# A change to a kernel

A Trainium2 kernel in raw Bass. Each change is traced through the code before it is run; then its result is given, and at the end why.

## The inputs

From the reference program:

~~~python
kernel_name = 'mk_conv_seq_d2_conv_nchw512_66f062'
~~~

The reference program's inputs, by name, type and shape:

~~~text
x: float32 [8, 512, 32, 32]
L0_conv_gn_w: float32 [512]
L0_conv_gn_b: float32 [512]
L0_conv_qkv_w: float32 [1536, 512]
L0_conv_qkv_b: float32 [1536]
L0_conv_proj_w: float32 [512, 512]
L0_conv_proj_b: float32 [512]
L1_conv_w_qkv: float32 [512, 1536]
L1_conv_b_qkv: float32 [1536]
L1_conv_w_proj: float32 [512, 512]
L1_conv_b_proj: float32 [512]
~~~

## The kernel

This version passes the check below. Parts that the changes do not touch are left out, as marked.

~~~python
from contextlib import ExitStack
import concourse.bass as bass
from concourse import mybir
F32 = mybir.dt.float32
F32R = mybir.dt.float32r
ALU = mybir.AluOpType
ACT = mybir.ActivationFunctionType
AX_X = mybir.AxisListType.X
P = 128
LAYERS = 2
HEADS = 8
BANK = 512
GROUPS = 32
# ... lines 14 to 20 stand in the diff
    between, after = [None] * SLOTS, [None] * SLOTS
    for u in range(SLOTS):
        if u % 4 == 3:
            between[u] = ("pv", 0, u // 4)
        if u % 4 == 0:
            between[u] = ("pv", 1, (u // 4 - 1) % 4)
    after[0], between[1] = ("vt", 0), ("vt", 1)
# ... lines 28 to 51 stand in the diff
    PAIRS = HEADS // 2
    D = C // HEADS
    SCALE = float(D) ** -0.5
    HALF = T // 2
    NC8 = T // P
    TURNS = LAYERS * IMAGES
    assert D == 64 and KC == 4 and PAIRS == 4 and HALF == BANK and NC8 * 2 == SLOTS
    with ExitStack() as ctx:
        def sb(name, shape, dt=F32):
# ... lines 61 to 72 stand in the diff
        klo = sb("k_lo", [P, 2, 2, T], F32R)
        vt = sb("v_channels", [P, T])
        vst = sb("v_pixels", [P, NC8, 4, D], F32R)
        probs = [sb(f"probs{i}", [P, T]) for i in range(4)]
        pt = [sb(f"probs_t{n}", [P, 2, NC8, 256], F32R) for n in ("hi", "lo")]
        o_half = sb("o_half", [P, 256])
        o_sum = sb("o_sum", [P, BANK])
        o_hi = sb("o_hi", [P, BANK], F32R)
# ... lines 81 to 83 left out
        bias = sb("bias", [P, LAYERS * PAIRS, 3])
        gnw = sb("gnw", [P, LAYERS, KC])
        gnb = sb("gnb", [P, LAYERS, KC])
# ... lines 87 to 93 stand in the diff
        cvar = sb("cvar", [P, KC])
        rstd = sb("rstd", [P, KC])
        power = sb("power", [P, KC])
        coef_a0 = sb("coef_a0", [P, KC])
        coef_a = sb("coef_a", [P, KC])
        coef_b = sb("coef_b", [P, KC])
# ... lines 100 to 102 left out
        ps_s = [ctx.enter_context(nc.psum_tensor(f"ps_scores{i}", [P, T], F32)) for i in range(2)]
        ps_t = ctx.enter_context(nc.psum_tensor("ps_transposed", [P, T], F32))
        ps_m = [ctx.enter_context(nc.psum_tensor(f"ps_small{i}", [P, BANK], F32)) for i in range(2)]
# ... lines 106 to 114 left out
        small_free = [sem(f"small_free{i}") for i in range(2)]
        to_act = sem("to_act")
        to_dve = sem("to_dve")
        hi_out = sem("hi_out")
        q_out = sem("q_out")
# ... lines 120 to 137 stand in the diff
        moments_ready = sem("moments_ready")
        var_ready = sem("var_ready")
        rstd_ready = sem("rstd_ready")
        coef_ready = sem("coef_ready")
        xn_ready = sem("xn_ready")
        x_hi = sem("x_hi")
        x_split = sem("x_split")
# ... lines 145 to 184 stand in the diff
                    for part in (HI, LO):
                        sp.dma_start(qst[part * D:part * D + D, par, h, :].bitcast(F32), nat[h * D:h * D + D, part, :].bitcast(F32)).then_inc(q_stacked, 16)
            def stack_k(par):
                sp.wait_ge(k_out, 1).then_inc(k_out, -1)
                for h in range(2):
# ... lines 190 to 244 stand in the diff
                h, qb = head_of(u), u // 2
                for half in range(2):
                    cols = slice(half * HALF, (half + 1) * HALF)
                    for n, k in enumerate((khi, klo)):
                        last = nc.tensor.matmul(ps_s[u % 2][:, cols], qst[:, par, h, qb * P:(qb + 1) * P], k[:, par, h, cols], start=n == 0, stop=n == 1)
                last.then_inc(scores_ready, 1)
            def transposes(u):
                pe.wait_ge(probs_ready, 1).then_inc(probs_ready, -1)
                for s in range(2):
                    pe.wait_ge(t_lo, 1).then_inc(t_lo, -1)
                    for c in range(4 * s, 4 * s + 4):
                        last = nc.tensor.transpose(ps_t[:, c * P:(c + 1) * P], probs[u % 4][:, c * P:(c + 1) * P], ident[:])
                    last.then_inc(t_ready, 1)
            def attend(key, h):
                out = start_small(key)
                for c in range(NC8):
                    for part in (HI, LO):
                        last = nc.tensor.matmul(out[:, 0:256], vst[:, c, 2 * h:2 * h + 2, :].rearrange("p a d -> p (a d)"), pt[part][:, h, c, :],
                                                start=c == 0 and part == HI, stop=c == NC8 - 1 and part == LO)
                last.then_inc(to_act, 1)
            def turn_v(key, half):
                out = start_small(key)
                for c in range(4):
                    last = nc.tensor.transpose(out[:, c * P:(c + 1) * P], vt[:, (4 * half + c) * P:(4 * half + c + 1) * P], ident[:])
                last.then_inc(to_act, 1)
# ... lines 270 to 276 stand in the diff
                out = start_small(key)
                nc.tensor.matmul(out[:, 0:2 * KC], averager[:], moments[:].rearrange("p c s -> p (c s)"), start=True, stop=True).then_inc(to_dve, 1)
            def group_var(key):
                pe.wait_ge(moments_ready, 1).then_inc(moments_ready, -1)
                out = start_small(key)
                nc.tensor.matmul(out[:, 0:KC], averager[:], cvar[:], start=True, stop=True).then_inc(to_dve, 1)
            def read_out(key):
                pe.wait_ge(small_free[bank[key]], 1)
            def run(key):
                kind = key[1]
                if kind == "pv":
                    attend(key, key[2])
                elif kind == "vt":
# ... lines 290 to 316 stand in the diff
            with pe.Fori(0, TURNS):
                for p in range(PAIRS):
# ... lines 319 to 325 stand in the diff
                            read_out((p, "k", 1))
                            pe.sem_inc(k_out, 1)
# ... lines 328 to 337 stand in the diff
                        if u + 3 == SLOTS:
                            pe.wait_ge(k_stacked, 128).then_inc(k_stacked, -128)
                        scores((u + 3) % SLOTS, par if u + 3 < SLOTS else 1 - par)
# ... lines 341 to 344 left out
            read_out((0, "pv", 1, 3))
            pe.sem_inc(o_out, 1)
            for c in range(KC):
# ... lines 348 to 354 stand in the diff
                act.wait_ge(max_ready, 1).then_inc(max_ready, -1)
                nc.scalar.activation(probs[u % 4][:], ps_s[u % 2][:], ACT.Exp, bias=neg_max[:, u % 2:u % 2 + 1],
                                     accum_out=row_sum[:, u % 2:u % 2 + 1]).then_inc(exp_done, 1)
# ... lines 358 to 369 stand in the diff
                h, q = head_of(u), u // 2 % 2 * P
                for s in range(2):
                    act.wait_ge(t_ready, 1).then_inc(t_ready, -1)
                    nc.scalar.activation(pt[HI][:, h, 4 * s:4 * s + 4, q:q + P], ps_t[:, s * BANK:(s + 1) * BANK].rearrange("p (c q) -> p c q", q=P), ACT.Copy).then_inc(t_hi, 1)
            def run(p, item, bias_of):
# ... lines 375 to 385 left out
                elif kind == "v":
                    add_bias_v(p, where[0], bias_of(2))
            def add_bias_v(p, half, bias_ap):
# ... lines 389 to 416 stand in the diff
                layer = i // IMAGES
                layer_next = (i + 1) // IMAGES % LAYERS
                layer_last = (i + TURNS - 1) // IMAGES % LAYERS
                for p in range(PAIRS):
                    pair = layer * PAIRS + p + 1 if p < 3 else layer_next * PAIRS
                    def bias_of(j):
                        return bias[:, bass.ds(pair, 1), j:j + 1].rearrange("p o j -> p (o j)")
                    after_last = None
                    for u, (between, after) in enumerate(zip(*schedule(p))):
# ... lines 426 to 443 stand in the diff
        def _(dve):
            def own(instruction):
                instruction.then_inc(dve_own, 1)
                dve.wait_ge(dve_own, 1).then_inc(dve_own, -1)
# ... lines 448 to 450 left out
            def inverse(u):
                dve.wait_ge(exp_done, 1).then_inc(exp_done, -1)
                dve.sem_inc(scores_free, 1)
                nc.vector.reciprocal(row_inv[:, u % 4:u % 4 + 1], row_sum[:, u % 2:u % 2 + 1]).then_inc(inv_ready, 1)
            def rest_qk(p, name, half, bias_ap):
# ... lines 456 to 458 left out
                nc.vector.scalar_tensor_tensor(out=nat[:, LO, cols], in0=ps_m[n][:], scalar=bias_ap, in1=nat[:, HI, cols].bitcast(F32),
                                               op0=ALU.add, op1=ALU.subtract).then_inc(small_free[n], 1)
            def sum_halves(p, h, qt):
# ... lines 462 to 464 left out
                nc.vector.tensor_tensor(o_sum[rows, (qt % 2) * 256:(qt % 2 + 1) * 256], ps_m[n][rows, 0:256], o_half[rows, :], ALU.add).then_inc(small_free[n], 1)
            def add_projection(p, half, c):
                dve.wait_ge(to_dve, 1).then_inc(to_dve, -1)
                n = bank[(p, "proj", half, c)]
                cols = slice(half * HALF, (half + 1) * HALF)
# ... lines 470 to 510 stand in the diff
                nc.vector.tensor_tensor(vst[:, 4 * half:4 * half + 4, 1:3, :], ps_m[n][:].rearrange("p (c h d) -> p c h d", c=4, h=2),
                                        vst[:, 4 * half:4 * half + 4, 0:4:3, :].bitcast(F32), ALU.subtract).then_inc(small_free[n], 1)
            def rest_t(u):
                h, q = head_of(u), u // 2 % 2 * P
                for s in range(2):
                    dve.wait_ge(t_hi, 1).then_inc(t_hi, -1)
                    nc.vector.tensor_tensor(pt[LO][:, h, 4 * s:4 * s + 4, q:q + P], ps_t[:, s * BANK:(s + 1) * BANK].rearrange("p (c q) -> p c q", q=P),
                                            pt[HI][:, h, 4 * s:4 * s + 4, q:q + P].bitcast(F32), ALU.subtract).then_inc(t_lo, 1)
            def run(p, item, bias_of):
# ... lines 520 to 524 left out
                elif kind == "vt":
                    rest_v(p, where[0])
# ... lines 527 to 543 stand in the diff
            nc.vector.memset(gate[:, 1, 0:1], 0.0)
            nc.vector.memset(gate[:, 1, 1:2], 1.0)
# ... lines 546 to 551 left out
            own(nc.vector.tensor_scalar(obias[:, 0, :], obias[:, 0, :], oscale[:, 0:1], None, ALU.mult))
            for n in range(2):
# ... lines 554 to 582 stand in the diff
                for p in range(PAIRS):
                    pair = layer * PAIRS + p + 1 if p < 3 else layer_next * PAIRS
                    def bias_of(j):
# ... lines 586 to 606 stand in the diff
        @block.gpsimd
        def _(pool):
            def own(instruction):
                instruction.then_inc(pool_own, 1)
                pool.wait_ge(pool_own, 1).then_inc(pool_own, -1)
# ... lines 612 to 626 stand in the diff
            own(nc.gpsimd.memset(ident[:], 0.0))
            nc.gpsimd.affine_select(out=ident[:], in_=ident[:], compare_op=ALU.not_equal, fill=1.0, base=0,
                                    pattern=[[-1, P]], channel_multiplier=1).then_inc(const_ready, 1)
            per_group = C // GROUPS
            own(nc.gpsimd.memset(averager[:], 1.0 / per_group))
            by_group = averager[:].rearrange("p (g m) -> p g m", m=per_group)
            own(nc.gpsimd.affine_select(out=by_group, in_=by_group, compare_op=ALU.is_ge, fill=0.0, base=0,
# ... lines 634 to 656 stand in the diff
    import concourse.bacc as bacc
    from concourse.bass_utils import run_bass_kernel_spmd
    B, C, H, W = x.shape
# ... lines 660 to 673 left out
        "pb": np.stack([lay_channels(L0_conv_proj_b), lay_channels(L1_conv_b_proj)]),
    }
# ... lines 676 to 682 stand in the diff
~~~

## The check

Each version is built for the chip and then run in the instruction-level simulator with its race detector on. The run must end, and the outputs must be finite and agree with the reference within bounds. A version can fail by a data race, a semaphore race, a deadlock, NaN or inf, wrong values, a read of memory that it has not written, or a refusal by the build. The simulator fills memory that was never written with NaN and refuses most reads of bytes that still belong to an earlier tile. The race detector takes semaphore waits and drains, with what follows from them, as order. Queue order serves between TensorE's matmuls and transposes, except in the row-tile case below; on another engine it does not order a compute instruction's write after an earlier compute instruction's read, whatever the distance. It also counts as data races, when nothing orders them, two engines on one PSUM bank and 32-partition quadrant, reads included; two matmuls from different row tiles of one tiling mode into one bank and quadrant; and two Pool instructions in which different Q7 cores both read or both write the same 16 partitions, the cores being counted from each operand's start partition. A wait on an engine's compute instruction covers its earlier compute instructions. Most reads of SBUF or PSUM bytes last written under another tensor's name are refused, padding included.

## Change 1, to the kernel above

~~~diff
--- before.py
+++ after.py
@@ -14,7 +14,16 @@
 EPS = 1e-6
 HI, LO = 0, 1
 SLOTS = 16
+STATS_PAIR = 1
+MEAN_SLOT, VAR_SLOT = 9, 15
 NORM_PAIR = 2
+NORM_SLOT = 6
+X_SLOTS = [(2, 10, 0, 0), (2, 11, 0, 1), (2, 12, 0, 2), (2, 14, 0, 3),
+           (2, 15, 1, 0), (3, 0, 1, 1), (3, 3, 1, 2), (3, 4, 1, 3)]
+K_OUT_SLOT = 11
+O_OUT_SLOTS = (1, 9)
+ACC_OUT_SLOT = 4
+SPLIT_W = {"v": (3, 4), "o": (6, 7), "q": (10, 11), "k": (14, 15)}
 def head_of(u):
     return u % 2
 def schedule(p):
@@ -28,24 +37,16 @@
     for c in range(4):
         after[2 + c] = ("proj", 1, c)
         after[11 + c] = ("proj", 0, c)
-    if p < 3:
-        places = {2: ("q", 0), 5: ("q", 1), 6: ("v", 0), 9: ("k", 0), 10: ("k", 1), 14: ("v", 1)}
-    else:
-        places = {5: ("q", 0), 6: ("q", 1), 9: ("k", 0), 10: ("k", 1), 13: ("v", 0), 14: ("v", 1)}
-    for u, item in places.items():
+    for u, item in {2: ("q", 0), 5: ("q", 1), 6: ("v", 0), 9: ("k", 0), 10: ("k", 1), 14: ("v", 1)}.items():
         between[u] = item
-    if p == NORM_PAIR:
-        after[9], after[10] = ("mean",), ("var",)
+    if p == STATS_PAIR:
+        after[MEAN_SLOT], after[VAR_SLOT] = ("mean",), ("var",)
     return between, after
 def group_banks():
     order = [(p, *item) for p in range(4) for pair in zip(*schedule(p)) for item in pair if item]
     assert len(order) % 2 == 0
     return {key: n % 2 for n, key in enumerate(order)}
-def q_out_slot(p):
-    return 1 + schedule(p)[0].index(("q", 1))
-K_OUT_SLOT = 11
-O_OUT_SLOTS = (1, 9)
-ACC_OUT_SLOT = 6
+Q_OUT_SLOT = 1 + schedule(0)[0].index(("q", 1))
 def build(nc, x, w, b, gn, pb, y):
     IMAGES, C, T = x.shape
     KC = C // P
@@ -61,12 +62,11 @@
             return ctx.enter_context(nc.sbuf_tensor(name, shape, dt))
         def sem(name):
             return ctx.enter_context(nc.semaphore(name))
-        split_w = nc.dram_tensor("split_w", (LAYERS * PAIRS, P, 4, 2, 512), F32, kind="Internal").ap()
         xs = sb("xs", [P, 2, KC, T], F32R)
         raw = sb("raw", [P, KC, T])
         acc = sb("acc", [P, KC, T])
-        wt = [sb(f"w_{n}", [P, 2, KC, P], F32R) for n in "qkv"]
-        wp = sb("w_proj", [P, 2, KC, P], F32R)
+        wt = {n: sb(f"w_{n}", [P, 2, KC, P], F32R) for n in "qkvo"}
+        stage = sb("w_stage", [P, KC, P])
         nat = sb("nat", [P, 2, T], F32R)
         qst = sb("q_stack", [P, 2, 2, T], F32R)
         khi = sb("k_hi", [P, 2, 2, T], F32R)
@@ -87,7 +87,6 @@
         gate = sb("gate", [P, LAYERS, 2])
         oscale = sb("oscale", [P, LAYERS])
         obias = sb("obias", [P, LAYERS, KC])
-        zero = sb("zero", [P, 1])
         stats = sb("stats", [P, KC, 2, 6])
         moments = sb("moments", [P, KC, 2])
         gmean = sb("gmean", [P, KC])
@@ -120,18 +119,21 @@
         k_out = sem("k_out")
         q_stacked = sem("q_stacked")
         k_stacked = sem("k_stacked")
-        w_used = sem("w_used")
-        w_ready = [sem(f"w_ready_{n}") for n in "qkv"]
-        wp_used = sem("wp_used")
-        wp_ready = sem("wp_ready")
+        w_first = [sem(f"w_first{i}") for i in range(3)]
+        stage_ready = sem("stage_ready")
+        stage_used = sem("stage_used")
+        wq_hi = sem("wq_hi")
+        wq_lo = sem("wq_lo")
+        w_hi = sem("w_hi")
+        w_ready = {n: sem(f"w_ready_{n}") for n in "qkvo"}
         o_out = sem("o_out")
+        o_hi_done = sem("o_hi_done")
         o_split = sem("o_split")
-        o_hi_done = sem("o_hi_done")
-        acc_ready = sem("acc_ready")
+        acc_ready = [sem(f"acc_ready{c}") for c in range(KC)]
         acc_done = sem("acc_done")
         out_ready = sem("out_ready")
-        stored = sem("stored")
-        copied = sem("copied")
+        stored = [sem(f"stored{c}") for c in range(KC)]
+        raw_first = [sem(f"raw_first{c}") for c in range(KC)]
         raw_ready = sem("raw_ready")
         raw_used = sem("raw_used")
         dve_own = sem("dve_own")
@@ -145,40 +147,24 @@
         params = sem("params")
         const_ready = sem("const_ready")
         pool_own = sem("pool_own")
-        w_raw = [sem(f"w_raw{i}") for i in range(2)]
-        w_hi = sem("w_hi")
-        w_lo = sem("w_lo")
-        w_stored = sem("w_stored")
         bank = group_banks()
-        w_slots = [probs[0], probs[1], probs[2], probs[3]]
-        LP = LAYERS * PAIRS
-        def pt_flat(part, s):
-            return pt[part][:, s].rearrange("p c q -> p (c q)")
+        KINDS = "qkvo"
+        def first_w(t, kind):
+            at = acc[:, 2, 0:BANK] if kind == "v" else acc[:, t, KINDS.index(kind) * BANK:(KINDS.index(kind) + 1) * BANK]
+            return at.rearrange("p (k m) -> p k m", k=KC)
         block = ctx.enter_context(nc.Block())
         @block.sync
         def _(sp):
+            for c in range(KC):
+                sp.dma_start(raw[:, c, :], x[0, c * P:(c + 1) * P, :]).then_inc(raw_first[c], 16)
+            sp.dma_start(acc[:, 0, :], w[0, :, 0:2, :].rearrange("p s n -> p (s n)")).then_inc(w_first[0], 16)
+            sp.dma_start(acc[:, 2, 0:BANK], w[0, :, 2, :]).then_inc(w_first[1], 16)
             sp.dma_start(bias[:], b.rearrange("t p j -> p t j")).then_inc(params, 16)
             sp.dma_start(gnw[:, 0, :], gn[0]).then_inc(params, 16)
             sp.dma_start(gnb[:, 0, :], gn[1]).then_inc(params, 16)
             sp.dma_start(obias[:], pb.rearrange("l p c -> p l c")).then_inc(params, 16)
-            for t in range(2):
-                for h in range(2):
-                    sp.dma_start(probs[2 * t + h][:], w[t, :, 2 * h:2 * h + 2, :].rearrange("p s n -> p (s n)")).then_inc(w_raw[t], 16)
-            sp.dma_start(raw[:], x[0].rearrange("(c p) t -> p c t", p=P)).then_inc(raw_ready, 16)
-            for t in range(LP):
-                s = t % 2
-                sp.wait_ge(w_lo, 1).then_inc(w_lo, -1)
-                for part in (HI, LO):
-                    sp.dma_start(split_w[t, :, :, part, :], pt_flat(part, s).bitcast(F32).rearrange("p (s n) -> p s n", s=4)).then_inc(w_stored, 16)
-                if t + 2 < LP:
-                    for h in range(2):
-                        sp.dma_start(probs[2 * s + h][:], w[t + 2, :, 2 * h:2 * h + 2, :].rearrange("p s n -> p (s n)")).then_inc(w_raw[s], 16)
-                sp.wait_ge(w_stored, 32 * (t + 1))
-                if t == 0:
-                    for j in range(3):
-                        sp.dma_start(wt[j][:].bitcast(F32), split_w[0, :, j].rearrange("p a (k m) -> p a k m", k=KC)).then_inc(w_ready[j], 16)
-                    sp.dma_start(wp[:].bitcast(F32), split_w[0, :, 3].rearrange("p a (k m) -> p a k m", k=KC)).then_inc(wp_ready, 16)
-            sp.dma_start(y[0:IMAGES].rearrange("i (a c) t -> (i a) (c t)", a=16), x.rearrange("i (a c) t -> (i a) (c t)", a=16)).then_inc(copied, 16)
+            sp.dma_start(acc[:, 1, :], w[1, :, 0:2, :].rearrange("p s n -> p (s n)")).then_inc(w_first[2], 16)
+            sp.dma_start(stage[:].rearrange("p k m -> p (k m)"), w[1, :, 2, :]).then_inc(stage_ready, 16)
             def stack_q(par):
                 sp.wait_ge(q_out, 1).then_inc(q_out, -1)
                 for h in range(2):
@@ -190,55 +176,65 @@
                     for dst, part in ((khi, HI), (klo, LO)):
                         for up in range(2):
                             sp.dma_start(dst[up * D:up * D + D, par, h, :].bitcast(F32), nat[h * D:h * D + D, part, :].bitcast(F32)).then_inc(k_stacked, 16)
-            def load_w(j, t):
-                sp.wait_ge(w_used, 1).then_inc(w_used, -1)
-                sp.dma_start(wt[j][:].bitcast(F32), split_w[bass.ds(t, 1), :, j].rearrange("o p a (k m) -> (o p) a k m", k=KC)).then_inc(w_ready[j], 16)
-            stack_q(0)
-            load_w(0, 1)
-            stack_k(0)
-            load_w(1, 1)
-            load_w(2, 1)
-            def store_image(at):
-                for c in range(KC):
-                    sp.wait_ge(out_ready, 1).then_inc(out_ready, -1)
-                    sp.dma_start(y[bass.ds(at, 1), c * P:(c + 1) * P, :].rearrange("o p t -> (o p) t"), acc[:, c, :]).then_inc(stored, 16)
-                sp.wait_ge(stored, KC * 16).then_inc(stored, -KC * 16)
-            with sp.Fori(0, TURNS) as i:
-                layer = i // IMAGES
+            def stage_w(kind, t):
+                sp.wait_ge(stage_used, 1).then_inc(stage_used, -1)
+                sp.dma_start(stage[:].rearrange("p k m -> p (k m)"),
+                             w[bass.ds(t, 1), :, KINDS.index(kind), :].rearrange("o p n -> (o p) n")).then_inc(stage_ready, 16)
+            def store(c, at):
+                sp.wait_ge(out_ready, 1).then_inc(out_ready, -1)
+                sp.dma_start(y[bass.ds(at, 1), c * P:(c + 1) * P, :].rearrange("o p t -> (o p) t"), acc[:, c, :]).then_inc(stored[c], 16)
+            def is_stored(c):
+                sp.wait_ge(stored[c], 16).then_inc(stored[c], -16)
+            def turn(i, layer, source, this, following, next_one):
                 layer_next = (i + 1) // IMAGES % LAYERS
                 for p in range(PAIRS):
-                    sp.wait_ge(wp_used, 1).then_inc(wp_used, -1)
-                    sp.dma_start(wp[:].bitcast(F32), split_w[bass.ds(layer * PAIRS + p, 1), :, 3].rearrange("o p a (k m) -> (o p) a k m", k=KC)).then_inc(wp_ready, 16)
-                    if p == 1:
-                        sp.wait_ge(raw_used, KC).then_inc(raw_used, -KC)
-                        sp.dma_start(raw[:], y[bass.ds(i + 1 + (i + 1) // IMAGES, 1)].rearrange("o (c p) t -> p (o c) t", p=P)).then_inc(raw_ready, 16)
-                    after = layer * PAIRS + p + 2 if p < 2 else layer_next * PAIRS + p - 2
+                    g2 = layer * PAIRS + p + 2 if p < 2 else layer_next * PAIRS + p - 2
+                    if p == 0:
+                        sp.wait_ge(raw_used, 2 * KC).then_inc(raw_used, -2 * KC)
+                        sp.dma_start(raw[:], following[bass.ds(next_one, 1)].rearrange("o (c p) t -> p (o c) t", p=P)).then_inc(raw_ready, 16)
+                    stage_w("o", layer * PAIRS + p)
+                    if p == 0:
+                        store(0, i)
                     stack_q((p + 1) % 2)
-                    load_w(0, after)
                     if p == 0:
-                        store_image(i + IMAGES)
-                        sp.wait_ge(copied, 16)
-                        sp.dma_start(acc[:], y[bass.ds(i + layer, 1)].rearrange("o (c p) t -> p (o c) t", p=P)).then_inc(acc_ready, 16)
+                        for c in range(1, KC):
+                            store(c, i)
+                            is_stored(c - 1)
+                            sp.dma_start(acc[:, c - 1, :], source[bass.ds(this, 1), (c - 1) * P:c * P, :].rearrange("o p t -> (o p) t")).then_inc(acc_ready[c - 1], 16)
+                    stage_w("q", g2)
+                    if p == 0:
+                        is_stored(KC - 1)
+                        sp.dma_start(acc[:, KC - 1, :], source[bass.ds(this, 1), (KC - 1) * P:C, :].rearrange("o p t -> (o p) t")).then_inc(acc_ready[KC - 1], 16)
                     stack_k((p + 1) % 2)
-                    load_w(1, after)
-                    load_w(2, after)
-            store_image(TURNS + IMAGES)
-            for j in range(3):
-                sp.wait_ge(w_ready[j], 16)
+                    stage_w("k", g2)
+                    stage_w("v", g2)
+            stack_q(0)
+            stack_k(0)
+            with sp.Fori(0, IMAGES - 1) as i:
+                turn(i, 0, x, i, x, i + 1)
+            with sp.Fori(IMAGES - 1, IMAGES) as i:
+                turn(i, 0, x, i, y, i - IMAGES + 2)
+            with sp.Fori(IMAGES, TURNS) as i:
+                turn(i, 1, y, i - IMAGES + 1, y, (i + 1) % IMAGES + 1)
+            for c in range(KC):
+                store(c, TURNS)
+            for c in range(KC):
+                is_stored(c)
+            sp.wait_ge(stage_ready, 16)
         @block.tensor
         def _(pe):
             def start_small(key):
                 n = bank[key]
                 pe.wait_ge(small_free[n], 1).then_inc(small_free[n], -1)
                 return ps_m[n]
-            def project_in(j, key, half):
+            def project_in(kind, key, half):
                 if half == 0:
-                    pe.wait_ge(w_ready[j], 16).then_inc(w_ready[j], -16)
+                    pe.wait_ge(w_ready[kind], 1).then_inc(w_ready[kind], -1)
                 out = start_small(key)
                 cols = slice(half * HALF, (half + 1) * HALF)
                 terms = [(wl, xl, k) for k in range(KC) for wl, xl in ((HI, HI), (HI, LO), (LO, HI))]
                 for n, (wl, xl, k) in enumerate(terms):
-                    last = nc.tensor.matmul(out[:], wt[j][:, wl, k, :], xs[:, xl, k, cols], start=n == 0, stop=n == len(terms) - 1)
+                    last = nc.tensor.matmul(out[:], wt[kind][:, wl, k, :], xs[:, xl, k, cols], start=n == 0, stop=n == len(terms) - 1)
                 last.then_inc(to_act, 1)
             def scores(u, par):
                 pe.wait_ge(scores_free, 1).then_inc(scores_free, -1)
@@ -270,7 +266,7 @@
             def project_out(key, c):
                 out = start_small(key)
                 for n, (wl, o) in enumerate(((HI, o_hi), (HI, o_lo), (LO, o_hi))):
-                    last = nc.tensor.matmul(out[:], wp[:, wl, c, :], o[:], start=n == 0, stop=n == 2)
+                    last = nc.tensor.matmul(out[:], wt["o"][:, wl, c, :], o[:], start=n == 0, stop=n == 2)
                 last.then_inc(to_dve, 1)
             def group_mean(key):
                 pe.wait_ge(moments_ready, 1).then_inc(moments_ready, -1)
@@ -290,27 +286,27 @@
                     turn_v(key, key[2])
                 elif kind == "proj":
                     if key[2:] == (0, 0):
-                        pe.wait_ge(wp_ready, 16).then_inc(wp_ready, -16)
+                        pe.wait_ge(w_ready["o"], 1).then_inc(w_ready["o"], -1)
                     if key[3] == 0:
                         pe.wait_ge(o_split, 1).then_inc(o_split, -1)
                     project_out(key, key[3])
                 elif kind in "qkv":
-                    project_in("qkv".index(kind), key, key[2])
+                    project_in(kind, key, key[2])
                 elif kind == "mean":
                     group_mean(key)
                 elif kind == "var":
                     group_var(key)
-            pe.wait_ge(const_ready, 2)
-            group_mean((NORM_PAIR, "mean"))
-            group_var((NORM_PAIR, "var"))
-            pe.wait_ge(x_split, KC).then_inc(x_split, -KC)
+            pe.wait_ge(const_ready, 3)
+            group_mean((STATS_PAIR, "mean"))
+            group_var((STATS_PAIR, "var"))
             for kind, out in (("q", q_out), ("k", k_out), ("v", None)):
                 for half in range(2):
+                    if kind == "q":
+                        pe.wait_ge(x_split, KC).then_inc(x_split, -KC)
                     run((3, kind, half))
                 if out is not None:
                     read_out((3, kind, 1))
                     pe.sem_inc(out, 1)
-            pe.wait_ge(wp_ready, 16).then_inc(wp_ready, -16)
             pe.wait_ge(k_stacked, 128).then_inc(k_stacked, -128)
             for u in range(3):
                 scores(u, 0)
@@ -319,7 +315,7 @@
                     par = p % 2
                     for u, (between, after) in enumerate(zip(*schedule(p))):
                         transposes(u)
-                        if u == q_out_slot(p):
+                        if u == Q_OUT_SLOT:
                             read_out((p, "q", 1))
                             pe.sem_inc(q_out, 1)
                         if u == K_OUT_SLOT:
@@ -328,10 +324,11 @@
                         if u in O_OUT_SLOTS:
                             read_out((p, "pv", 1, 3 if u == O_OUT_SLOTS[0] else 1))
                             pe.sem_inc(o_out, 1)
-                        if p == 0 and u == ACC_OUT_SLOT:
-                            read_out((p, "proj", 1, 3))
+                        if p == 0 and ACC_OUT_SLOT <= u < ACC_OUT_SLOT + KC:
+                            if u == ACC_OUT_SLOT + KC - 1:
+                                read_out((p, "proj", 1, KC - 1))
                             pe.sem_inc(acc_done, 1)
-                        if p == PAIRS - 1 and u == 5:
+                        if p == PAIRS - 1 and between in (("q", 0), ("q", 1)):
                             pe.wait_ge(x_split, KC).then_inc(x_split, -KC)
                         if between:
                             run((p, *between))
@@ -348,7 +345,7 @@
                 run((0, "proj", 1, c))
             read_out((0, "proj", 1, 2))
             read_out((0, "proj", 1, 3))
-            pe.sem_inc(acc_done, 1)
+            pe.sem_inc(acc_done, KC)
         @block.scalar
         def _(act):
             def exps(u):
@@ -358,12 +355,11 @@
             def round_qk(p, name, half, bias_ap):
                 act.wait_ge(to_act, 1).then_inc(to_act, -1)
                 nc.scalar.activation(nat[:, HI, half * HALF:(half + 1) * HALF], ps_m[bank[(p, name, half)]][:], ACT.Identity, bias=bias_ap).then_inc(hi_out, 1)
-                if half == 1:
-                    act.sem_inc(w_used, 1)
             def round_v(p, half):
                 act.wait_ge(to_act, 1).then_inc(to_act, -1)
                 nc.scalar.activation(vst[:, 4 * half:4 * half + 4, 0:4:3, :], ps_m[bank[(p, "vt", half)]][:].rearrange("p (c h d) -> p c h d", c=4, h=2), ACT.Copy).then_inc(hi_out, 1)
             def finish(c, at):
+                act.wait_ge(acc_done, 1).then_inc(acc_done, -1)
                 nc.scalar.activation(acc[:, c, :], acc[:, c, :], ACT.Identity, bias=obias[:, bass.ds(at, 1), c:c + 1].rearrange("p o c -> p (o c)"),
                                      scale=oscale[:, bass.ds(at, 1)]).then_inc(out_ready, 1)
             def round_t(u):
@@ -389,28 +385,34 @@
                 act.wait_ge(to_act, 1).then_inc(to_act, -1)
                 n = bank[(p, "v", half)]
                 nc.scalar.activation(vt[:, half * HALF:(half + 1) * HALF], ps_m[n][:], ACT.Identity, bias=bias_ap).then_inc(small_free[n], 1)
-                if half == 1:
-                    act.sem_inc(w_used, 1)
             def far_half(p, h, qt):
                 act.wait_ge(to_act, 1).then_inc(to_act, -1)
                 nc.scalar.activation(o_half[h * D:(h + 1) * D, :], ps_m[bank[(p, "pv", h, qt)]][(1 - h) * D:(2 - h) * D, 0:256], ACT.Copy).then_inc(hi_out, 1)
             def normalise(c):
                 nc.scalar.activation(raw[:, c, :], raw[:, c, :], ACT.Identity, bias=coef_b[:, c:c + 1], scale=coef_a[:, c:c + 1]).then_inc(xn_ready, 1)
-            for t in range(LP):
-                act.wait_ge(w_raw[t % 2], 32 * (t // 2 + 1))
-                if t >= 2:
-                    act.wait_ge(w_stored, 32 * (t - 1))
-                flat = pt_flat(HI, t % 2)
-                nc.scalar.activation(flat[:, 0:512], probs[2 * (t % 2)][:, 0:512], ACT.Copy, scale=SCALE)
-                nc.scalar.activation(flat[:, 512:1024], probs[2 * (t % 2)][:, 512:1024], ACT.Copy)
-                nc.scalar.activation(flat[:, 1024:2048], probs[2 * (t % 2) + 1][:], ACT.Copy).then_inc(w_hi, 1)
+            def round_w(kind, source):
+                nc.scalar.activation(wt[kind][:, HI], source, ACT.Copy, scale=SCALE if kind == "q" else 1.0).then_inc(wq_hi if kind == "q" else w_hi, 1)
+            def round_staged(kind):
+                act.wait_ge(stage_ready, 16).then_inc(stage_ready, -16)
+                round_w(kind, stage[:])
+            def round_o():
+                act.wait_ge(o_out, 1).then_inc(o_out, -1)
+                nc.scalar.activation(o_hi[:], o_sum[:], ACT.Copy).then_inc(o_hi_done, 1)
+            act.wait_ge(w_first[0], 16)
+            round_w("q", first_w(0, "q"))
+            round_w("k", first_w(0, "k"))
+            act.wait_ge(w_first[1], 16)
+            round_w("v", first_w(0, "v"))
             act.wait_ge(coef_ready, 1).then_inc(coef_ready, -1)
             for c in range(KC):
                 normalise(c)
             for kind in "qkv":
                 for half in range(2):
                     run(3, (kind, half), lambda j: bias[:, 0, j:j + 1])
-            act.wait_ge(w_stored, 32 * LP)
+                if kind == "q":
+                    act.wait_ge(w_first[2], 16)
+                if kind != "v":
+                    round_w(kind, first_w(1, kind))
             exps(0)
             exps(1)
             with act.Fori(0, TURNS) as i:
@@ -426,18 +428,21 @@
                         run(p, after_last, bias_of)
                         round_t(u)
                         exps((u + 2) % SLOTS)
+                        if u in O_OUT_SLOTS:
+                            round_o()
                         run(p, between, bias_of)
                         after_last = after
                         if p == 0 and ACC_OUT_SLOT <= u < ACC_OUT_SLOT + KC:
-                            if u == ACC_OUT_SLOT:
-                                act.wait_ge(acc_done, 1).then_inc(acc_done, -1)
                             finish(u - ACC_OUT_SLOT, layer_last)
-                        if p == NORM_PAIR and u >= 12:
-                            if u == 12:
+                        for kind, (hi_slot, _) in SPLIT_W.items():
+                            if u == hi_slot:
+                                round_staged(kind)
+                        if p == NORM_PAIR and NORM_SLOT <= u < NORM_SLOT + KC:
+                            if u == NORM_SLOT:
                                 act.wait_ge(coef_ready, 1).then_inc(coef_ready, -1)
-                            normalise(u - 12)
+                            normalise(u - NORM_SLOT)
             far_half(0, 1, 3)
-            act.wait_ge(acc_done, 1).then_inc(acc_done, -1)
+            round_o()
             for c in range(KC):
                 finish(c, LAYERS - 1)
         @block.vector
@@ -470,41 +475,58 @@
                 nc.vector.tensor_tensor(acc[:, c, cols], ps_m[n][:], acc[:, c, cols], ALU.add).then_inc(small_free[n], 1)
             def channel_stats(n):
                 c, half = n // 2, n % 2
-                if n == 0:
-                    dve.wait_ge(raw_ready, 16).then_inc(raw_ready, -16)
-                own(nc.vector.bn_stats(stats[:, c, half, :], raw[:, c, half * HALF:(half + 1) * HALF]))
+                nc.vector.bn_stats(stats[:, c, half, :], raw[:, c, half * HALF:(half + 1) * HALF]).then_inc(dve_own, 1)
             def channel_moments():
+                dve.wait_ge(dve_own, 2 * KC).then_inc(dve_own, -2 * KC)
                 for c in range(KC):
                     last = nc.vector.bn_aggr(moments[:, c, :], stats[:, c])
                 last.then_inc(moments_ready, 1)
-            def group_means():
+            def last_step():
+                dve.wait_ge(dve_own, 1).then_inc(dve_own, -1)
+            def group_mean():
                 dve.wait_ge(to_dve, 1).then_inc(to_dve, -1)
-                n = bank[(NORM_PAIR, "mean")]
-                own(nc.vector.tensor_copy(gmean[:], ps_m[n][:, 0:2 * KC].rearrange("p (c s) -> p c s", s=2)[:, :, 0]))
-                dve.sem_inc(small_free[n], 1)
-                own(nc.vector.tensor_tensor(cvar[:], moments[:, :, 0], gmean[:], ALU.subtract))
-                own(nc.vector.tensor_tensor(cvar[:], cvar[:], cvar[:], ALU.mult))
+                nc.vector.tensor_copy(gmean[:], ps_m[bank[(STATS_PAIR, "mean")]][:, 0:2 * KC].rearrange("p (c s) -> p c s", s=2)[:, :, 0]).then_inc(dve_own, 1)
+            def deviation():
+                last_step()
+                dve.sem_inc(small_free[bank[(STATS_PAIR, "mean")]], 1)
+                nc.vector.tensor_tensor(cvar[:], moments[:, :, 0], gmean[:], ALU.subtract).then_inc(dve_own, 1)
+            def deviation_squared():
+                last_step()
+                nc.vector.tensor_tensor(cvar[:], cvar[:], cvar[:], ALU.mult).then_inc(dve_own, 1)
+            def channel_variance():
+                last_step()
                 nc.vector.tensor_tensor(cvar[:], cvar[:], moments[:, :, 1], ALU.add).then_inc(moments_ready, 1)
-            def group_vars():
+            def group_variance():
                 dve.wait_ge(to_dve, 1).then_inc(to_dve, -1)
-                n = bank[(NORM_PAIR, "var")]
-                own(nc.vector.tensor_scalar(rstd[:], ps_m[n][:, 0:KC], EPS, None, ALU.add))
-                dve.sem_inc(small_free[n], 1)
-                dve.sem_inc(var_ready, 1)
-            def coefficients(at):
+                n = bank[(STATS_PAIR, "var")]
+                nc.vector.tensor_scalar(rstd[:], ps_m[n][:, 0:KC], EPS, None, ALU.add).then_inc(var_ready, 1)
+            def coef_1(at):
                 dve.wait_ge(rstd_ready, 1).then_inc(rstd_ready, -1)
-                w_ap = gnw[:, bass.ds(at, 1), :].rearrange("p o c -> p (o c)")
-                b_ap = gnb[:, bass.ds(at, 1), :].rearrange("p o c -> p (o c)")
-                on = gate[:, bass.ds(at, 1), 0:1].rearrange("p o c -> p (o c)")
-                off = gate[:, bass.ds(at, 1), 1:2].rearrange("p o c -> p (o c)")
-                own(nc.vector.tensor_tensor(coef_a0[:], rstd[:], w_ap, ALU.mult))
-                own(nc.vector.tensor_tensor(coef_b[:], gmean[:], coef_a0[:], ALU.mult))
-                own(nc.vector.tensor_tensor(coef_b[:], b_ap, coef_b[:], ALU.subtract))
-                own(nc.vector.tensor_scalar(coef_b[:], coef_b[:], on, None, ALU.mult))
-                nc.vector.tensor_scalar(coef_a[:], coef_a0[:], on, off, ALU.mult, ALU.add).then_inc(coef_ready, 1)
-            def round_x(c):
-                dve.wait_ge(xn_ready, 1).then_inc(xn_ready, -1)
-                nc.vector.tensor_copy(xs[:, HI, c, :], raw[:, c, :]).then_inc(x_hi, 1)
+                dve.sem_inc(small_free[bank[(STATS_PAIR, "var")]], 1)
+                nc.vector.tensor_tensor(coef_a0[:], rstd[:], gnw[:, bass.ds(at, 1), :].rearrange("p o c -> p (o c)"), ALU.mult).then_inc(dve_own, 1)
+            def coef_2(at):
+                last_step()
+                nc.vector.tensor_tensor(coef_b[:], gmean[:], coef_a0[:], ALU.mult).then_inc(dve_own, 1)
+            def coef_3(at):
+                last_step()
+                nc.vector.tensor_tensor(coef_b[:], gnb[:, bass.ds(at, 1), :].rearrange("p o c -> p (o c)"), coef_b[:], ALU.subtract).then_inc(dve_own, 1)
+            def coef_4(at):
+                last_step()
+                nc.vector.tensor_scalar(coef_b[:], coef_b[:], gate[:, bass.ds(at, 1), 0:1].rearrange("p o c -> p (o c)"), None, ALU.mult).then_inc(dve_own, 1)
+            def coef_5(at):
+                last_step()
+                nc.vector.tensor_scalar(coef_a[:], coef_a0[:], gate[:, bass.ds(at, 1), 0:1].rearrange("p o c -> p (o c)"),
+                                        gate[:, bass.ds(at, 1), 1:2].rearrange("p o c -> p (o c)"), ALU.mult, ALU.add).then_inc(coef_ready, 1)
+            def round_x(half, c):
+                cols = slice(half * HALF, (half + 1) * HALF)
+                nc.vector.tensor_copy(xs[:, HI, c, cols], raw[:, c, cols]).then_inc(x_hi, 1)
+            def rest_wq(source):
+                dve.wait_ge(wq_hi, 1).then_inc(wq_hi, -1)
+                nc.vector.scalar_tensor_tensor(out=wt["q"][:, LO], in0=source, scalar=SCALE, in1=wt["q"][:, HI].bitcast(F32),
+                                               op0=ALU.mult, op1=ALU.subtract).then_inc(wq_lo, 1)
+            def pass_wq():
+                dve.wait_ge(wq_lo, 1).then_inc(wq_lo, -1)
+                dve.sem_inc(w_ready["q"], 1)
             def rest_v(p, half):
                 dve.wait_ge(hi_out, 1).then_inc(hi_out, -1)
                 n = bank[(p, "vt", half)]
@@ -527,17 +549,13 @@
                 elif kind in ("q", "k"):
                     rest_qk(p, kind, where[0], bias_of("qk".index(kind)))
                 elif kind == "proj":
-                    if p == 0 and tuple(where) == (0, 0):
-                        dve.wait_ge(acc_ready, 16).then_inc(acc_ready, -16)
-                    add_projection(p, *where)
-                    if tuple(where) == (1, KC - 1):
-                        dve.sem_inc(wp_used, 1)
-                elif kind == "mean":
-                    group_means()
-                elif kind == "var":
-                    group_vars()
+                    half, c = where
+                    if p == 0 and half == 0:
+                        dve.wait_ge(acc_ready[c], 16).then_inc(acc_ready[c], -16)
+                    add_projection(p, half, c)
             nc.vector.memset(vst[:].rearrange("p c a d -> p (c a d)").bitcast(F32), 0.0)
-            nc.vector.memset(acc[:].rearrange("p c t -> p (c t)"), 0.0)
+            nc.vector.memset(acc[:, 2, BANK:], 0.0)
+            nc.vector.memset(acc[:, 3, :], 0.0)
             nc.vector.memset(o_sum[:], 0.0)
             nc.vector.memset(gate[:, 0, 0:1], 1.0)
             nc.vector.memset(gate[:, 0, 1:2], 0.0)
@@ -554,29 +572,34 @@
                 dve.sem_inc(small_free[n], 1)
             dve.sem_inc(scores_free, 2)
             dve.sem_inc(t_lo, 2)
-            for t in range(LP):
-                dve.wait_ge(w_hi, 1).then_inc(w_hi, -1)
-                hi, lo = pt_flat(HI, t % 2).bitcast(F32), pt_flat(LO, t % 2)
-                if t >= 2:
-                    dve.wait_ge(w_stored, 32 * (t - 1))
-                nc.vector.scalar_tensor_tensor(out=lo[:, 0:512], in0=probs[2 * (t % 2)][:, 0:512], scalar=SCALE, in1=hi[:, 0:512], op0=ALU.mult, op1=ALU.subtract)
-                nc.vector.tensor_tensor(lo[:, 512:1024], probs[2 * (t % 2)][:, 512:1024], hi[:, 512:1024], ALU.subtract)
-                nc.vector.tensor_tensor(lo[:, 1024:2048], probs[2 * (t % 2) + 1][:], hi[:, 1024:2048], ALU.subtract).then_inc(w_lo, 1)
-            for n in range(2 * KC):
-                channel_stats(n)
+            rest_wq(first_w(0, "q"))
+            pass_wq()
+            for c in range(KC):
+                dve.wait_ge(raw_first[c], 16)
+                channel_stats(2 * c)
+                channel_stats(2 * c + 1)
             channel_moments()
-            group_means()
-            group_vars()
-            coefficients(0)
-            for c in range(KC):
-                round_x(c)
+            group_mean()
+            deviation()
+            deviation_squared()
+            channel_variance()
+            group_variance()
+            for step in (coef_1, coef_2, coef_3, coef_4, coef_5):
+                step(0)
+            dve.wait_ge(xn_ready, KC).then_inc(xn_ready, -KC)
+            for half in range(2):
+                for c in range(KC):
+                    round_x(half, c)
             for kind in "qk":
                 for half in range(2):
                     run(3, (kind, half), lambda j: bias[:, 0, j:j + 1])
-            dve.wait_ge(w_stored, 32 * LP)
+                if kind == "q":
+                    rest_wq(first_w(1, "q"))
+                    pass_wq()
             maxima(0)
             maxima(1)
             inverse(0)
+            inverse(1)
             with dve.Fori(0, TURNS) as i:
                 layer = i // IMAGES
                 layer_next = (i + 1) // IMAGES % LAYERS
@@ -586,21 +609,34 @@
                         return bias[:, bass.ds(pair, 1), j:j + 1].rearrange("p o j -> p (o j)")
                     after_last = None
                     for u, (between, after) in enumerate(zip(*schedule(p))):
-                        inverse((u + 1) % SLOTS)
                         maxima((u + 2) % SLOTS)
                         run(p, after_last, bias_of)
                         rest_t(u)
+                        inverse((u + 2) % SLOTS)
                         run(p, between, bias_of)
                         after_last = after
-                        if p == NORM_PAIR:
-                            if u < 8:
-                                channel_stats(u)
-                            if u == 8:
-                                channel_moments()
-                            if u == 11:
-                                coefficients(layer_next)
-                        if p == PAIRS - 1 and u < KC:
-                            round_x(u)
+                        if u == SPLIT_W["q"][1]:
+                            rest_wq(stage[:])
+                        if u == SPLIT_W["q"][1] + 1:
+                            pass_wq()
+                            dve.sem_inc(stage_used, 1)
+                        if p == STATS_PAIR and u < 2 * KC:
+                            if u == 0:
+                                dve.wait_ge(raw_ready, 16).then_inc(raw_ready, -16)
+                            channel_stats(u)
+                        if p == STATS_PAIR and u == 2 * KC:
+                            channel_moments()
+                        if p == STATS_PAIR and MEAN_SLOT < u <= MEAN_SLOT + 4:
+                            (group_mean, deviation, deviation_squared, channel_variance)[u - MEAN_SLOT - 1]()
+                        if p == NORM_PAIR and u == 0:
+                            group_variance()
+                        if p == NORM_PAIR and 0 < u < NORM_SLOT:
+                            (coef_1, coef_2, coef_3, coef_4, coef_5)[u - 1](layer_next)
+                        for *at, half, c in X_SLOTS:
+                            if at == [p, u]:
+                                if half == 0:
+                                    dve.wait_ge(xn_ready, 1).then_inc(xn_ready, -1)
+                                round_x(half, c)
             sum_halves(0, 1, 3)
             for c in range(KC):
                 add_projection(0, 1, c)
@@ -612,15 +648,19 @@
             def scale_probs(u):
                 pool.wait_ge(inv_ready, 1).then_inc(inv_ready, -1)
                 nc.gpsimd.tensor_tensor(probs[u % 4][:], probs[u % 4][:], row_inv[:, u % 4:u % 4 + 1].to_broadcast([P, T]), ALU.mult).then_inc(probs_ready, 1)
-            def split_o():
-                pool.wait_ge(o_out, 1).then_inc(o_out, -1)
-                own(nc.gpsimd.tensor_tensor(o_hi[:], o_sum[:], zero[:, 0:1].to_broadcast([P, BANK]), ALU.add))
+            def rest_o():
+                pool.wait_ge(o_hi_done, 1).then_inc(o_hi_done, -1)
                 nc.gpsimd.tensor_tensor(o_lo[:], o_sum[:], o_hi[:].bitcast(F32), ALU.subtract).then_inc(o_split, 1)
-            def rest_x(c):
+            def rest_x(half, c):
                 pool.wait_ge(x_hi, 1).then_inc(x_hi, -1)
-                own(nc.gpsimd.tensor_tensor(xs[:, LO, c, :], raw[:, c, :], xs[:, HI, c, :].bitcast(F32), ALU.subtract))
+                cols = slice(half * HALF, (half + 1) * HALF)
+                own(nc.gpsimd.tensor_tensor(xs[:, LO, c, cols], raw[:, c, cols], xs[:, HI, c, cols].bitcast(F32), ALU.subtract))
                 pool.sem_inc(x_split, 1)
                 pool.sem_inc(raw_used, 1)
+            def rest_w(kind, source):
+                pool.wait_ge(w_hi, 1).then_inc(w_hi, -1)
+                own(nc.gpsimd.tensor_tensor(wt[kind][:, LO], source, wt[kind][:, HI].bitcast(F32), ALU.subtract))
+                pool.sem_inc(w_ready[kind], 1)
             def inverse_root():
                 pool.wait_ge(var_ready, 1).then_inc(var_ready, -1)
                 nc.gpsimd.tensor_tensor(rstd[:], rstd[:], power[:], ALU.pow).then_inc(rstd_ready, 1)
@@ -634,23 +674,35 @@
                                         pattern=[[-per_group, P // per_group], [0, per_group]], channel_multiplier=1))
             nc.gpsimd.affine_select(out=by_group, in_=by_group, compare_op=ALU.is_ge, fill=0.0, base=per_group - 1,
                                     pattern=[[per_group, P // per_group], [0, per_group]], channel_multiplier=-1).then_inc(const_ready, 1)
-            nc.gpsimd.memset(zero[:], 0.0)
-            own(nc.gpsimd.memset(power[:], -0.5))
+            nc.gpsimd.memset(power[:], -0.5)
+            nc.gpsimd.memset(pt[HI][:, 1].rearrange("p c q -> p (c q)").bitcast(F32), 0.0)
+            own(nc.gpsimd.memset(pt[LO][:, 1].rearrange("p c q -> p (c q)").bitcast(F32), 0.0))
+            pool.sem_inc(const_ready, 1)
+            for kind in "kv":
+                rest_w(kind, first_w(0, kind))
             inverse_root()
-            for c in range(KC):
-                rest_x(c)
+            for half in range(2):
+                for c in range(KC):
+                    rest_x(half, c)
+            rest_w("k", first_w(1, "k"))
             scale_probs(0)
+            scale_probs(1)
             with pool.Fori(0, TURNS):
                 for p in range(PAIRS):
                     for u in range(SLOTS):
-                        scale_probs((u + 1) % SLOTS)
+                        scale_probs((u + 2) % SLOTS)
                         if u in O_OUT_SLOTS:
-                            split_o()
-                        if p == NORM_PAIR and u == 11:
+                            rest_o()
+                        for kind in "kvo":
+                            if u == SPLIT_W[kind][1]:
+                                rest_w(kind, stage[:])
+                                pool.sem_inc(stage_used, 1)
+                        if p == NORM_PAIR and u == 0:
                             inverse_root()
-                        if p == PAIRS - 1 and u < KC:
-                            rest_x(u)
-            split_o()
+                        for *at, half, c in X_SLOTS:
+                            if at == [p, u]:
+                                rest_x(half, c)
+            rest_o()
 def kernel(x, L0_conv_gn_w, L0_conv_gn_b, L0_conv_qkv_w, L0_conv_qkv_b, L0_conv_proj_w, L0_conv_proj_b,
            L1_conv_w_qkv, L1_conv_b_qkv, L1_conv_w_proj, L1_conv_b_proj):
     import numpy as np
@@ -676,7 +728,7 @@
     arrays = {k: np.ascontiguousarray(a) for k, a in arrays.items()}
     nc = bacc.Bacc("TRN2", target_bir_lowering=False, num_devices=1)
     aps = [nc.dram_tensor(n, a.shape, mybir.dt.from_np(a.dtype), kind="ExternalInput").ap() for n, a in arrays.items()]
-    y = nc.dram_tensor("y", (3 * B + 1, C, H * W), F32, kind="ExternalOutput").ap()
+    y = nc.dram_tensor("y", (2 * B + 1, C, H * W), F32, kind="ExternalOutput").ap()
     build(nc, *aps, y)
     r = run_bass_kernel_spmd(nc, [arrays], core_ids=[0])
-    return r.results[0]["y"][2 * B + 1:].reshape(B, C, H, W)
+    return r.results[0]["y"][B + 1:].reshape(B, C, H, W)
~~~

### Trace

1. The diff, hunk by hunk.
 - Constants: new slots for statistics, normalisation, x splits and weight splits. `SPLIT_W` gives v (3,4), o (6,7), q (10,11), k (14,15). `ACC_OUT_SLOT` goes from 6 to 4.
 - `schedule`: one `between` map for all pairs. mean/var move to pair 1, slots 9 and 15.
 - Buffers: DRAM `split_w` goes. `wt` becomes a dict over "qkvo", replacing `w_proj`. `stage` is added and `zero` goes.
 - Semaphores: per-kind `w_ready`, `w_hi`, `wq_hi`, `wq_lo`, `stage_ready`, `stage_used`, and per-channel `acc_ready`, `stored`, `raw_first`.
 - SP: first weights go into `acc`, later ones through `stage`. There are three Fori loops, and sources are x or y.
 - PE: waits renamed, `const_ready` 3, prologue wait on `wp_ready` removed, `acc_done` stepped four times.
 - ACT: rounds staged weights and o_hi; `finish` waits per channel.
 - DVE: statistics and coefficients split over slots; q low part; `inverse` two ahead.
 - Pool: low parts of k, v, o and x; memsets of `pt[...][:, 1]`; `scale_probs` two ahead.
 - Host: y shrinks to 2B+1 images.

2. Does the single `stage` buffer keep its order? The SP prologue loads `w[1, :, 2, :]`, kind v. In pair 0, ACT rounds at slots 3, 6, 10 and 14, in the order v, o, q, k. SP issues o, q, k, v, each after `stage_used`, so the loads match the v, o, q, k consumption. Pool releases at 4, 7 and 15, and DVE releases q at slot 12 after `pass_wq`. Pool's `rest_w` waits `w_hi`, which ACT's read raises, so the release covers ACT too. The q release follows `wq_lo`. The last v load of the run stays pending, and `sp.wait_ge(stage_ready, 16)` collects it. The rotation holds.

3. Group numbers. v for pair p+1 is computed at slots 6 and 14. The prologue staged v of group 1 for p=0. After p=0, g2=2 is staged and consumed at slot 3 of p=1, which computes pair 2. For q, the split at slots 10/11 of p=0 is g2=2, used at slots 2 and 5 of p=1. For the last pair, p=3, layer 0, g2 = layer_next*4+1, used by pair 0 of the next turn. These agree.

4. Overwriting weights while PE reads them? `wt["o"]` HI is rewritten at ACT slot 6. ACT's `round_t(6)` before it waits `t_ready` from `transposes(6)`, and PE reads the o weights last in `("proj", 1, 3)` at slot 5. The Trainium skill says matmuls start and complete in program order, so the read is finished. q at slot 10 follows the read at slot 5. k at 14 follows slot 10. v at 3 follows slot 14 of the pair before. No overlap.

5. `acc` as first weight storage. Group 0 q,k take `acc[:, 0]`, v takes `acc[:, 2, 0:BANK]`, group 1 q,k take `acc[:, 1]`. The memsets cover `acc[:, 2, BANK:]` and `acc[:, 3]`, so every byte is written. ACT waits `w_first[0]`, `[1]` and `[2]` in turn, and DVE and Pool follow through `wq_hi` and `w_hi`. The first overwrite of `acc[:, 1]` is a projection add at turn 0; it follows Pool's `own` on the k split, then `scale_probs`, `probs_ready`, PE, `to_dve`. Ordered.

6. `inverse((u + 2) % SLOTS)`. `exps(u+2)` overwrites `row_sum` column u%2 after `max_ready` from `maxima(u+2)`. DVE issues that maximum after `inverse(u)`, and a wait on an engine's compute instruction covers the earlier compute ones. `row_inv` and `probs` have four slots. This closes.

7. `raw`. Eight `raw_used` increments come from two halves times four chunks, and SP waits for `2 * KC`. Statistics run at pair 1, normalise at pair 2 slots 6 to 9, and x splits run from slot 10 on. `x_split` is waited for in fours before q half 0 at slot 2 and half 1 at slot 5; half-1 splits end at (3,4). No cycle is seen here.

8. Every new name needs a writer before its first read. `wt["q"]`, `wt["k"]` and `wt["v"]` are rounded in the ACT prologue by `round_w("q", ...)`, `round_w("k", ...)`, `round_w("v", ...)`, with low parts from `rest_wq` and `for kind in "kv": rest_w(...)`. Who writes `wt["o"]`? The first writer is `round_staged("o")` at slot 6 of pair 0, and for LO `rest_w("o", stage[:])` at slot 7.

9. When is `wt["o"]` first read? `after[2 + c] = ("proj", 1, c)` holds for every p, so turn 0, pair 0 runs key (0, "proj", 1, 0) at slot 2. `run` waits `w_ready["o"]` only for `key[2:] == (0, 0)`. For (1, 0) it waits only `o_split`. That is met: `o_out` rises at slot 1, then `round_o`, then `rest_o`. `project_out` then reads `wt["o"][:, HI, 0, :]` and `wt["o"][:, LO, 0, :]`. Slots 3, 4 and 5 read c = 1, 2, 3.

10. Could something fill it earlier? The removed prologue had `sp.dma_start(wp[:]...)`, and PE had `pe.wait_ge(wp_ready, 16)` before the loop; both went. The replacement SP prologue writes only `raw`, `acc`, `stage` and parameters. DVE memsets `vst`, parts of `acc`, `o_sum` and `gate`. Pool memsets `pt[...][:, 1]`, which serves the phantom `("pv", 1, 3)` of the first slot, but nothing serves the phantom projection. The omitted lines are unchanged, and `wt` was a list without an o entry before, so they cannot name it.

11. Can SP or ACT get ahead and fill it by luck? ACT reaches slot 6 only after `t_ready` of slot 6, which PE raises after its slot 2 to 5 projections. So the four reads precede the write on every schedule. The bytes are NaN fill. The first product goes through `add_projection` into `acc` and would be stored in y[0], outside the returned slice, but the read itself is already a fault.

12. Weighing: buffer rotation, weight overwrite, `acc` reuse and the statistics order hold in the printed lines. The certain fault is the first-turn projection at slot 2 reading never-written `w_o`. The report may name the NaN that follows, but the cause is the unwritten read. The forecast is a failure by that read.

Verdict before the run: it reads memory that it has not written, or goes out of bounds (chance of passing: 7 in 100).

### Result

The version read memory that it had not written, or went out of bounds.

~~~text
RuntimeError: Attempt to read data for sbuf tensor w_o (id: 12) accessed memory that's uninitialized
~~~

## Trying a fix

Steps 8 to 10 found it: `w_o` in the message is `wt["o"]`, read by the first `("proj", 1, 0)`; id 12 is only its number. Pool zeroes it before `const_ready` reaches 3. Two later faults are mended too: late `small_free` releases and `rest_o` unordered against `o_sum`.

~~~diff
--- before.py
+++ after.py
@@ -487,7 +487,7 @@
                 dve.wait_ge(to_dve, 1).then_inc(to_dve, -1)
                 nc.vector.tensor_copy(gmean[:], ps_m[bank[(STATS_PAIR, "mean")]][:, 0:2 * KC].rearrange("p (c s) -> p c s", s=2)[:, :, 0]).then_inc(dve_own, 1)
-            def deviation():
                 last_step()
                 dve.sem_inc(small_free[bank[(STATS_PAIR, "mean")]], 1)
+            def deviation():
                 nc.vector.tensor_tensor(cvar[:], moments[:, :, 0], gmean[:], ALU.subtract).then_inc(dve_own, 1)
             def deviation_squared():
@@ -500,8 +500,9 @@
                 dve.wait_ge(to_dve, 1).then_inc(to_dve, -1)
                 n = bank[(STATS_PAIR, "var")]
-                nc.vector.tensor_scalar(rstd[:], ps_m[n][:, 0:KC], EPS, None, ALU.add).then_inc(var_ready, 1)
+                own(nc.vector.tensor_scalar(rstd[:], ps_m[n][:, 0:KC], EPS, None, ALU.add))
+                dve.sem_inc(small_free[n], 1)
+                dve.sem_inc(var_ready, 1)
             def coef_1(at):
                 dve.wait_ge(rstd_ready, 1).then_inc(rstd_ready, -1)
-                dve.sem_inc(small_free[bank[(STATS_PAIR, "var")]], 1)
                 nc.vector.tensor_tensor(coef_a0[:], rstd[:], gnw[:, bass.ds(at, 1), :].rearrange("p o c -> p (o c)"), ALU.mult).then_inc(dve_own, 1)
             def coef_2(at):
@@ -676,4 +677,5 @@
                                     pattern=[[per_group, P // per_group], [0, per_group]], channel_multiplier=-1).then_inc(const_ready, 1)
             nc.gpsimd.memset(power[:], -0.5)
+            nc.gpsimd.memset(wt["o"][:].rearrange("p a k m -> p (a k m)").bitcast(F32), 0.0)
             nc.gpsimd.memset(pt[HI][:, 1].rearrange("p c q -> p (c q)").bitcast(F32), 0.0)
             own(nc.gpsimd.memset(pt[LO][:, 1].rearrange("p c q -> p (c q)").bitcast(F32), 0.0))
@@ -691,7 +693,7 @@
                 for p in range(PAIRS):
                     for u in range(SLOTS):
-                        scale_probs((u + 2) % SLOTS)
                         if u in O_OUT_SLOTS:
                             rest_o()
+                        scale_probs((u + 2) % SLOTS)
                         for kind in "kvo":
                             if u == SPLIT_W[kind][1]:
~~~

PE's wait for `const_ready` 3 covers the memset. In pair 1, `("pv", 0, 2)` needs the mean's bank before `deviation` frees it; in pair 2, `("vt", 0)` needs the variance's bank before `coef_1`; both are now freed at the read. At slot 9 `rest_o` now precedes `scale_probs(11)`, so `transposes(11)` orders the `o_sum` write after it. Remaining risk: left-out waits, and another `dve_own` user between the statistics steps. Chance of passing: 77 in 100.

The patched version passed the check.

The pass confirms that the memset cures the unwritten read. By the code, the earlier bank releases and `rest_o` before `scale_probs` mend two further faults, but no run showed either one or tested these hunks alone, and both rest partly on left-out lines, although the try states them flatly. In slots 1 and 9 `scale_probs` now waits behind `o_hi_done`, and DVE again waits at once for its read of each statistics bank, as before the change; the rest of the change stays. The patched version was not run on a chip.

## Why change 1 failed

The rule comes from the message and the check: a matmul's read of SBUF that nothing wrote is refused. Before the change, the prologue DMA into `wp` and PE's `wp_ready` wait protected this read.

By the code, a chip's returned values would not suffer from this read: `start=n == 0` overwrites PSUM in later groups, `acc` is reloaded by DMA after its store, and y[0], which no later load reads, is dropped by `[B + 1:]`. The memset therefore changes no returned value; it makes the read a defined one.

The trace in hindsight. Steps 9 to 11 decided it, with the right cause. Step 10 leaves out that the SP prologue's `stack_q(0)` and `stack_k(0)` also write `qst`, `khi` and `klo`; none of these is `wt["o"]`. Step 7, "No cycle is seen here", misses a cycle in the statistics that it places, and by that cycle step 12, "the statistics order hold", is false. In pair 1, `deviation` frees the mean's bank only after DVE's slot 11 `run(p, between, bias_of)`, whose pv needs that bank. The variance's bank, freed in `coef_1`, likely blocks `("vt", 0)` in the same way. This likely deadlock comes later than the reported read; PE's lines that run `after` and the lines of ACT and DVE that serve pv are left out.

Step 6 checks the longer lead of `inverse` for `row_sum`, `row_inv` and `probs`, but not what the longer lead of `scale_probs` does to `o_sum`. At slot 9 `scale_probs(11)` came before `rest_o`, so `transposes(11)` no longer ordered DVE's `o_sum` write at slot 11 after Pool's read. The proj at slot 11 waits `o_split` only after that slot's pv. That is likely a data race, which no run reached. The result settles that no left-out line had written all the bytes of `w_o` that this read takes.

To carry over. When a prologue load and its wait are replaced by loads inside a loop, check the first trip for leftover work from a previous trip that reads the buffer before its first in-loop write. When a bank's release moves a slot later, check which work needs that bank before it. When one engine's work is issued further ahead, check which later waits had covered the instructions that it now precedes.
